# A change to a kernel

A Trainium2 kernel in raw Bass. Each change is traced through the code before it is run; then its result is given, and at the end why.

## The inputs

From the reference program:

~~~python
kernel_name = 'mk_flamingo_gated_d1_seqx_r8_3b58e6'
~~~

The reference program's inputs, by name, type and shape:

~~~text
x: float32 [8, 128, 512]
ctx_4096: float32 [8, 128, 512]
mask_BxSxS2_bk0: bool [8, 128, 128]
g_xattn: float32 [1]
g_ffn: float32 [1]
L0_xattn_position_bias: float32 [32, 128, 128]
L0_xattn_ln_weight: float32 [512]
L0_xattn_w_q: float32 [4096, 512]
L0_xattn_w_k: float32 [4096, 512]
L0_xattn_w_v: float32 [4096, 512]
L0_xattn_w_out: float32 [512, 4096]
L0_ffn_base_W: float32 [512, 512]
L0_ffn_gate_W: float32 [28, 512]
L0_ffn_lora_A: float32 [28, 8, 512]
L0_ffn_lora_B: float32 [28, 512, 8]
~~~

## The kernel

This version passes the check below. Parts that the changes do not touch are left out, as marked.

~~~python
from contextlib import ExitStack
import concourse.bass as bass
from concourse import mybir
F32 = mybir.dt.float32
F32R = mybir.dt.float32r
U8 = mybir.dt.uint8
U32 = mybir.dt.uint32
ALU = mybir.AluOpType
ACT = mybir.ActivationFunctionType
AX = mybir.AxisListType
P = 128
B, S, D = 8, 128, 512
H, DH = 32, 128
# ... lines 14 to 17 left out
T = B * S
C = D // P
HP = 2
NPH = H // HP
HALF = T // 2
UNITS = HP * 2
BU = B // 2
VC = B // 2
PROJ0 = 2 * UNITS + VC
PROJ = UNITS + VC
BANKS = 4
WQ, WK, WV, WO = range(4)
# ... lines 30 to 32 left out
ERH = ER // 2
G = B // 2
WARM = 9
LG = 256
NQ = NPH - 1
PRODUCTS = 7
POSTS = 5
# ... lines 40 to 42 left out
def build(nc, x, ctx_t, weights, bias, mask, g_x, g_f, ln_w, out):
    ctx = ExitStack()
    with ctx:
# ... lines 46 to 55 left out
        qt, kt = sb("qt", [P, HP, T]), sb("kt", [P, HP, T])
# ... lines 57 to 59 left out
        bias_sb = sb("bias_sb", [P, HP, S])
        comb = sb("comb", [P, HP, B, S])
        mask_u8 = sb("mask_u8", [P, B, S], U8)
        mask_add = sb("mask_add", [P, B, S])
        row_any = sb("row_any", [P, B])
        attn = sb("attn", [P, C * T])
        neg_max, row_sum, row_scale = (sb(n, [P, UNITS, BU]) for n in ("neg_max", "row_sum", "row_scale"))
# ... lines 67 to 80 left out
        score_ps = [bank(f"score_ps{i}") for i in range(2)]
        turn_ps, pv_ps = bank("turn_ps"), bank("pv_ps")
        proj_ps = [bank(f"proj_ps{i}") for i in range(BANKS)]
        q_spill = nc.dram_tensor("q_spill", (NPH, P, HP, T), F32, kind="Internal").ap()
        probs = attn[:, 0:UNITS * BU * S].rearrange("p (n b s) -> p n b s", n=UNITS, b=BU)
        probs_t = attn[:, UNITS * BU * S:].rearrange("p (t j b s) -> p t j b s", t=2, j=HP, b=BU)
# ... lines 87 to 100 left out
        ctx_raw = [t[:, i, :] for t in (qt, kt) for i in range(HP)]
        xn = comb[:, :, :, :].rearrange("p h (a b) s -> p (h a) (b s)", b=D // S)
        xf = v_sb[:, :, :].rearrange("p (i n) d -> p i (n d)", n=2)
        result = attn[:, 0:UNITS * D].rearrange("p (n d) -> p n d", n=UNITS)
        x_again = [w_raw[:, i // 2, (i % 2) * D:(i % 2 + 1) * D] for i in range(6)] + [qt[:, 0, i * D:(i + 1) * D] for i in range(2)]
        base_w = [w[:, 0:2, :].rearrange("p a (c n) -> p (a c) n", n=D) for w in (w_hi, w_lo)]
        lg_w = [w[:, 2, :].rearrange("p (c n) -> p c n", n=LG) for w in (w_hi, w_lo)]
        lb_w = [w[0:ERH, 3, :].rearrange("p (e n) -> p e n", n=D) for w in (w_hi, w_lo)]
        xn_ps = [score_ps[0], score_ps[1], turn_ps, pv_ps]
        at_last = (ct_hi, ct_lo)
# ... lines 111 to 119 stand in the diff
        def half(t):
            return slice(t * HALF, (t + 1) * HALF)
        def lg_ps(i):
            return (turn_ps, pv_ps)[i % G // 2][:, (i % 2) * LG:(i % 2 + 1) * LG]
        hgt_ps = proj_ps[3][0:ERH, :].rearrange("p (i e s) -> p i e s", i=2, e=2)
# ... lines 125 to 132 left out
        q_prod, q_copied, q_post, q_in = sem("q_prod"), sem("q_copied"), sem("q_post"), sem("q_in")
        q_stored = {k: sem(f"q_stored{k[0]}{k[1]}") for k in ((0, 0), (0, 1), (1, 0), (1, 1))}
        bias_in, mask_in, small_in = sem("bias_in"), sem("mask_in"), sem("small_in")
# ... lines 136 to 147 left out
        proj_done, proj_copied = sem("proj_done"), sem("proj_copied")
        scores_done, biased, max_done = sem("scores_done"), sem("biased"), sem("max_done")
        exp_done, scaled, probs_done = sem("exp_done"), sem("scaled"), sem("probs_done")
# ... lines 151 to 160 left out
        def _(sp):
            def load_w(k, p):
                sp.dma_start(w_raw[:, k, :], weights[p, k] if isinstance(p, int)
# ... lines 164 to 168 left out
            sp.dma_start(w_raw[:, WK, 0:WN // 2], weights[0, WK][:, 0:WN // 2]).then_inc(wk_half_in, 16)
            load_ctx(0, 0)
            load_ctx(1, 0)
            sp.dma_start(w_raw[:, WK, WN // 2:WN], weights[0, WK][:, WN // 2:WN]).then_inc(w_in[WK], 16)
# ... lines 173 to 181 left out
            sp.dma_start(lnw[:, :], ln_w.rearrange("(a n) -> a n", a=1).to_broadcast([P, D])).then_inc(small_in, 16)
            sp.dma_start(gates[:, 0:1], g_x.rearrange("(a n) -> a n", a=1).to_broadcast([P, 1])).then_inc(small_in, 16)
            sp.dma_start(gates[:, 1:2], g_f.rearrange("(a n) -> a n", a=1).to_broadcast([P, 1])).then_inc(small_in, 16)
            load_w(WQ, 0)
            sp.dma_start(mask_u8[:, :, :], mask.rearrange("b q k -> q b k")).then_inc(mask_in, 16)
            sp.dma_start(bias_sb[:, :, :], bias[0]).then_inc(bias_in, 16)
            sp.wait_ge(wv_half_lo, 1)
            for k in (WK, WV, WQ):
# ... lines 190 to 195 left out
            def store_q(i, j, t):
                to = q_spill[i + 1] if isinstance(i, int) else q_spill[bass.ds(i + 1, 1)].rearrange("a p j t -> p (a j) t")
                sp.dma_start(to[:, j, half(t)], q_buf[:, j, half(t)]).then_inc(q_stored[j, t], 16)
            load_forms(0)
            def q_phase(i):
                sp.wait_ge(q_copied, i * COPIES + 3)
                store_q(i, 0, 0)
                if not isinstance(i, int) or i < NQ - 1:
                    load_forms(i + 1)
                sp.wait_ge(q_post, i * POSTS + 2)
                store_q(i, 0, 1)
                sp.wait_ge(q_post, i * POSTS + 4)
                store_q(i, 1, 0)
                sp.wait_ge(q_post, i * POSTS + 5)
                store_q(i, 1, 1)
            q_phase(0)
            with sp.Fori(1, NQ - 1) as i:
                q_phase(i)
            sp.wait_ge(qs_lo, NQ * SF)
            load_w(WO, 0)
            q_phase(NQ - 1)
            def load_bias(p):
                sp.wait_ge(comb_done, p * HP)
                sp.dma_start(bias_sb[:, :, :], bias[p] if isinstance(p, int)
# ... lines 220 to 223 left out
            def load_q(p):
                sp.wait_ge(scores_done, p * UNITS)
                sp.dma_start(qt[:, :, :], q_spill[p] if isinstance(p, int)
                             else q_spill[bass.ds(p, 1)].rearrange("a p j t -> p (a j) t")).then_inc(q_in, 16)
            load_bias(1)
            for k in (WK, WV):
                refill(k, 2)
            refill(WO, 1)
            for s in q_stored.values():
                sp.wait_ge(s, 16 * NQ)
            with sp.Fori(1, LAST) as p:
                load_q(p)
                load_bias(p + 1)
                refill(WK, p + 2)
# ... lines 238 to 257 left out
        def _(pool):
# ... lines 259 to 265 left out
            def rest(k, p, hi=None, lo=None):
                hi, lo = (w_hi[:, k, :], w_lo[:, k, :]) if hi is None else (hi, lo)
                pool.wait_ge(w_hi_done[k], p + 1)
                pool.tensor_tensor(lo, w_raw[:, k, :], hi.bitcast(F32), ALU.subtract).then_inc(w_lo_done[k], 1)
            def add_mask(p):
                pool.wait_ge(bias_in, (p + 1) * 16)
                for j in range(HP):
                    if isinstance(p, int) and p == 0:
# ... lines 274 to 276 left out
                    pool.tensor_tensor(comb[:, j, :, :], mask_add[:, :, :],
                                       bias_sb[:, j:j + 1, :].to_broadcast([P, B, S]), ALU.add).then_inc(comb_done, 1)
# ... lines 279 to 281 left out
            pool.wait_ge(wv_half_hi, 1)
            pool.tensor_tensor(w_lo[:, WV, 0:WN // 2], w_raw[:, WV, 0:WN // 2], w_hi[:, WV, 0:WN // 2].bitcast(F32),
                               ALU.subtract).then_inc(wv_half_lo, 1)
            pool.wait_ge(pow_const, 1)
# ... lines 286 to 292 stand in the diff
                if not isinstance(i, int) or i:
                    pool.wait_ge(qs_hi, i * SF)
                    pool.wait_ge(qs_lo, i * SF)
                pool.tensor_tensor(s[0], wq_block(1, 0), wq_block(1, 1), ALU.add).then_inc(s_step, 1)
# ... lines 297 to 305 left out
            s_forms(0)
            rest_s(0, 0, 0)
            pool.wait_ge(t_hi_done, 2)
            pool.tensor_tensor(tf_lo[:, 3, :, :], t_raw[3], tf_hi[:, 3, :, :].bitcast(F32), ALU.subtract).then_inc(t_lo_pool, 1)
# ... lines 310 to 315 stand in the diff
                rest_s(i + 1, 1, 1)
                rest_s(i + 1, 2, 3)
                rest_s(i + 1, 3, 2)
            with pool.Fori(0, NQ - 1) as i:
                q_phase(i)
            pool.wait_ge(mask_in, 16)
            pool.tensor_scalar(mask_add[:, :, :], mask_u8[:, :, :], 1.0, -NEG, ALU.subtract, ALU.mult).then_inc(mask_done, 1)
            pool.wait_ge(mask_done, 1)
            add_mask(0)
            rest(WV, 1)
            rest(WO, 0)
            pool.wait_ge(w_hi_done[WQ], 2)
            pool.tensor_tensor(w_lo[:, WQ, :], w_raw[:, WQ, :], w_hi[:, WQ, :].bitcast(F32), ALU.subtract).then_inc(w_lo_done[WQ], 1)
            with pool.Fori(1, LAST) as p:
                add_mask(p)
                for k in (WK, WV):
                    rest(k, p + 1)
                rest(WO, p)
            add_mask(LAST)
            rest(WK, NPH)
            rest(WO, LAST, *wo_last)
            rest(WV, NPH)
            for g in range(2):
                inverse_root(3 + g, slice(g * G, (g + 1) * G), 1)
                if g == 0:
                    rest(WO, NPH)
        @block.scalar
        def _(act):
            def lead(k, p, hi=None):
                act.wait_ge(w_in[k], (p + 1) * 16)
                act.activation(w_hi[:, k, :] if hi is None else hi, w_raw[:, k, :], ACT.Copy).then_inc(w_hi_done[k], 1)
            def copy_proj(p, n, i, dst):
                act.wait_ge(proj_done, n + 1 if isinstance(p, int) and p == 0 else so_far(p) + (n + 1))
                act.activation(dst, proj_ps[i][:, :], ACT.Copy).then_inc(proj_copied, 1)
            def q_at(u):
                return qt[:, u % HP, half(u // HP)]
            def k_at(u):
                return kt[:, u % HP, half(u // HP)]
            def v_dst(m):
                return v_sb[:, 2 * m:2 * m + 2, :].rearrange("p b d -> p (b d)")
            def exps(a, u):
                act.wait_ge(max_done, a * UNITS + (u + 1))
                for i in range(BU):
                    e = act.activation(probs[:, u, i, :], probs[:, u, i, :], ACT.Exp,
                                       bias=neg_max[:, u, i:i + 1], accum_out=row_sum[:, u, i:i + 1])
                e.then_inc(exp_done, 1)
            def lead_at(a, u, hi=at_hi):
                act.wait_ge(pv_done, a * UNITS + (u + 1))
                act.activation(hi[:, u % HP, half(u // HP)], pv_bank(a, u)[:, :], ACT.Copy).then_inc(at_hi_done, 1)
# ... lines 365 to 378 left out
            act.activation(w_hi[:, WK, 0:WN // 2], w_raw[:, WK, 0:WN // 2], ACT.Copy).then_inc(wk_half_hi, 1)
            lead_ctx(0, 0)
            lead_ctx(1, 0)
            act.wait_ge(w_in[WK], 16)
            act.activation(w_hi[:, WK, WN // 2:WN], w_raw[:, WK, WN // 2:WN], ACT.Copy).then_inc(w_hi_done[WK], 1)
# ... lines 384 to 387 left out
            for m in range(2):
                copy_proj(0, m, m, k_at(m))
# ... lines 390 to 392 left out
            for m in range(2, UNITS):
                copy_proj(0, m, m, k_at(m))
            for m in range(2):
                copy_proj(0, UNITS + m, m, v_dst(m))
            act.wait_ge(small_in, 48)
            act.activation(tanh_g[:, :], gates[:, :], ACT.Tanh).then_inc(tanh_done, 1)
            lead(WQ, 0)
# ... lines 400 to 403 left out
            copy_proj(0, UNITS + 2, 2, v_dst(2))
            for i in range(G):
                raw_xt(i)
            copy_proj(0, UNITS + 3, 0, q_at(0))
            for i in range(G, B):
                lead_xt(i)
# ... lines 410 to 416 stand in the diff
            def lead_s(i, n):
                act.wait_ge(s_step, i * SF + (n + 1))
                act.activation(columns(w_hi, WO, n), columns(w_raw, WO, n), ACT.Copy).then_inc(qs_hi, 1)
            def lead_t(n):
# ... lines 421 to 437 stand in the diff
                act.activation(dst, ps[:, :], ACT.Copy).then_inc(q_copied, 1)
            def q_phase(i):
                first, last = (isinstance(i, int) and i == k for k in (0, NQ - 1))
                product(i, 1)
                if not first:
                    act.wait_ge(q_post, i * POSTS - 2)
                copy_product(i, s_copy, p1_ps)
                if first:
                    lead_t(1)
                elif not last:
                    lead_a(i + 1, 0, 0, 0)
                product(i, 2)
                if first:
                    act.wait_ge(t_lo_pool, 1)
                else:
# ... lines 453 to 460 stand in the diff
                product(i, 3)
                if first:
                    act.wait_ge(t_done, TF)
                else:
                    act.wait_ge(q_stored[0, 0], i * 16)
                copy_product(i, q_buf[:, 0, half(0)], p1_ps)
                if last:
                    return
                lead_a(i + 1, 1, 0, 1)
                product(i, 4)
                lead_a(i + 1, 2, 1, 1)
                product(i, 5)
                lead_s(i + 1, 1)
                product(i, 6)
                lead_s(i + 1, 3)
# ... lines 476 to 481 stand in the diff
            lead(WV, 1)
            product(NQ - 1, 7)
            lead(WO, 0)
            act.wait_ge(w_in[WQ], 16 * (NPH + 1))
            act.activation(w_hi[:, WQ, :], w_raw[:, WQ, :], ACT.Copy).then_inc(w_hi_done[WQ], 1)
            def iteration(p):
                a = p - 1
                def chunk(n):
# ... lines 490 to 497 stand in the diff
                chunk(3)
                lead(WK, p + 1)
                lead_at(a, 0)
                lead_at(a, 1)
                chunk(UNITS)
                if isinstance(p, int):
                    return
                chunk(UNITS + 1)
                lead_at(a, 2)
                lead_at(a, 3)
                chunk(UNITS + 2)
                chunk(UNITS + 3)
                lead(WV, p + 1)
                act.wait_ge(out_done, p * B)
                lead(WO, p)
            with act.Fori(1, LAST) as p:
                iteration(p)
            iteration(LAST)
            def last_v(m):
                copy_proj(LAST, UNITS + m, m, v_dst(m))
            exps(LAST, 0)
            last_v(1)
            exps(LAST, 1)
            lead_at(LAST - 1, 2)
# ... lines 522 to 534 stand in the diff
                if i >= G:
                    act.wait_ge(xf_turned, i - G + 1)
                act.activation(xf[:, i % G, :], acc[:, i, :], ACT.Identity, bias=shift[:, i:i + 1],
                               scale=root[:, 0, i:i + 1]).then_inc(xf_done, 1)
            def lead_xf(i):
                act.wait_ge(xf_turned, i + 1)
                act.activation(xt_hi[:, :, i * P:(i + 1) * P], score_ps[i % 2][:, :].rearrange("p (c s) -> p c s", c=C),
# ... lines 542 to 555 left out
            lead(WO, NPH)
# ... lines 557 to 567 left out
        def _(dve):
            steps = [0]
            def ordered(ins):
                steps[0] += 1
                ins.then_inc(dve_step, 1)
                dve.wait_ge(dve_step, steps[0])
            def refine(n, at, kinds):
                v, r, t = (b[:, 0:kinds, at] for b in (root_of, root, newton))
                dve.wait_ge(rstd0_done, n)
                ordered(dve.tensor_tensor(t, r, r, ALU.mult))
                ordered(dve.scalar_tensor_tensor(out=t, in0=t, scalar=-0.5, in1=v, op0=ALU.mult, op1=ALU.mult))
                ordered(dve.scalar_tensor_tensor(out=r, in0=t, scalar=1.5, in1=r, op0=ALU.add, op1=ALU.mult))
            def variances(at):
                for i in range(at.start, at.stop):
                    ordered(dve.bn_aggr(mean_var[:, i, :], stats[:, i, :]))
# ... lines 583 to 590 left out
            rest_w(WK, slice(0, WN // 2), wk_half_hi, wk_half_lo)
            rest_ctx(0, 0)
            rest_ctx(1, 0)
            rest_w(WK, slice(WN // 2, WN), w_hi_done[WK], w_lo_done[WK])
# ... lines 595 to 609 left out
            def x_variances(g):
                at, _ = group(g)
                ordered(variances(at))
                ordered(dve.reciprocal(newton[:, 1, at], root_of[:, 0, at]))
                ordered(dve.tensor_tensor(newton[:, 1, at], newton[:, 1, at], mean_var[:, at, 1], ALU.mult))
                dve.tensor_scalar(root_of[:, 1, at], newton[:, 1, at], EPS, None, ALU.add).then_inc(var_done, 1)
            def norm_x(g, tiles):
                def layer(i):
                    dve.tensor_scalar(acc[:, i, :], acc[:, i, :], mean_var[:, i, 0:1], root[:, 0, i:i + 1],
                                      ALU.subtract, ALU.mult).then_inc(acc_done, 1)
                layer(tiles[0])
                for i in tiles:
# ... lines 622 to 626 left out
                    dve.scalar_tensor_tensor(out=xn[:, i % G, :], in0=acc[:, i, :], scalar=root[:, 1, i:i + 1], in1=lnw[:, :],
                                             op0=ALU.mult, op1=ALU.mult).then_inc(xn_done, 1)
            first, second = group(0)[0], group(1)[0]
            x_stats(0)
            ordered(x_stats(1))
# ... lines 632 to 637 left out
            ordered(x_stats(3))
# ... lines 639 to 653 left out
            def rest_a(i, n, j, k):
                dve.wait_ge(qa_hi, i * AF + (n + 1))
                dve.tensor_tensor(columns(w_lo, WQ, n), wq_block(j, k), columns(w_hi, WQ, n).bitcast(F32),
                                  ALU.subtract).then_inc(qa_lo, 1)
            dve.wait_ge(xt_raw_done, B)
            t_form(0, b_block(0, 1), b_block(0, 0))
            dve.wait_ge(t_done, 1)
# ... lines 661 to 672 stand in the diff
                if j is not None and not (isinstance(i, int) and i == 0):
                    dve.wait_ge(q_stored[j, t], i * 16)
                dve.tensor_tensor(dst, ps, add, ALU.add).then_inc(q_post, 1)
            def q_phase(i):
                last = isinstance(i, int) and i == NQ - 1
                if not last:
                    rest_a(i + 1, 0, 0, 0)
                    rest_a(i + 1, 1, 0, 1)
                dve.wait_ge(q_copied, i * COPIES + 1)
                dve.wait_ge(t_lo_dve, 3) if isinstance(i, int) and i == 0 else dve.wait_ge(q_post, i * POSTS)
                post(i, 5, t_sum, p6_ps[:, :], s_copy)
                if not last:
                    rest_a(i + 1, 2, 1, 1)
                dve.wait_ge(q_post, i * POSTS + 1)
                post(i, 6, q_buf[:, 0, half(1)], p5_ps[:, :], t_sum, 0, 1)
                post(i, 7, v_sum, p6_ps[:, :], s_copy)
                dve.wait_ge(q_post, i * POSTS + 3)
                post(i, 4, q_buf[:, 1, half(0)], p2_ps[:, :], v_sum, 1, 0)
# ... lines 691 to 708 stand in the diff
            def normalise(a, u):
# ... lines 710 to 721 stand in the diff
                    for k in range(0, S, Q32):
                        tr = dve.transpose(probs_t[k:k + Q32, t, :, :, q:q + Q32].rearrange("k j b q -> k (j b) q"),
                                           probs[q:q + Q32, HP * t:HP * t + HP, :, k:k + Q32].rearrange("q j b k -> q (j b) k"))
                tr.then_inc(turn_copied, 1)
            def copy_turned(a, u):
                dve.wait_ge(turned, u + 1)
                dve.tensor_copy(probs_t[:, u // HP, u % HP, :, :], turn_ps[:, :].rearrange("p (b s) -> p b s", b=BU)).then_inc(turn_copied, 1)
            def rest_at(a, u, hi=at_hi, lo=at_lo):
                dve.wait_ge(at_hi_done, a * UNITS + (u + 1))
                to = (slice(0, P), u % HP, half(u // HP))
                dve.tensor_tensor(lo[to], pv_bank(a, u)[:, :], hi[to].bitcast(F32), ALU.subtract).then_inc(at_split, 1)
            def add_out(a, b):
# ... lines 734 to 759 stand in the diff
            dve.wait_ge(acc_done, B * LAST)
            def residual(i):
                dve.wait_ge(x2_in[i], 16)
                dve.scalar_tensor_tensor(out=acc[:, i, :], in0=acc[:, i, :], scalar=tanh_g[:, 0:1], in1=x_again[i],
                                         op0=ALU.mult, op1=ALU.add).then_inc(resid_done, 1)
            def last_out(i):
                dve.wait_ge(resid_done, i + 1)
                dve.wait_ge(out_done, (LAST - 1) * B + i + 1)
                dve.scalar_tensor_tensor(out=acc[:, i, :], in0=proj_ps[i % BANKS][:, :], scalar=tanh_g[:, 0:1],
                                         in1=acc[:, i, :], op0=ALU.mult, op1=ALU.add).then_inc(acc_done, 1)
            def statistics(i):
                dve.wait_ge(acc_done, B * LAST + i + 1)
                return dve.bn_stats(stats[:, i, :], acc[:, i, :])
            def second_norm(g):
                at = slice(g * G, (g + 1) * G)
                refine(3 + g, at, 1)
                dve.scalar_tensor_tensor(out=shift[:, at], in0=mean_var[:, at, 0], scalar=-1.0, in1=root[:, 0, at],
                                         op0=ALU.mult, op1=ALU.mult).then_inc(shift_done, 1)
            def best(g):
# ... lines 779 to 781 left out
                ordered(m)
# ... lines 783 to 786 left out
                ordered(m)
                ordered(dve.tensor_copy(top_f[:, at, :], top_i[:, at, :]))
            def gate(g):
                at = slice(g * G, (g + 1) * G)
                dve.wait_ge(e_gap_done, g + 1)
                ordered(dve.tensor_scalar(gate1[:, at], e_gap[:, at], 1.0, 1.0 / SCALING, ALU.add, ALU.mult))
                ordered(dve.reciprocal(gate1[:, at], gate1[:, at]))
                ordered(dve.tensor_tensor(gate2[:, at], gate1[:, at], e_gap[:, at], ALU.mult))
                for i in range(g * G, (g + 1) * G):
                    dve.tensor_scalar(pick1[:, i % G, :], expert_id[:, :], top_f[:, i, 0:1], gate1[:, i:i + 1], ALU.is_equal, ALU.mult)
                    m = dve.tensor_scalar(pick2[:, i % G, :], expert_id[:, :], top_f[:, i, 1:2], gate2[:, i:i + 1],
                                          ALU.is_equal, ALU.mult)
                ordered(m)
                ordered(dve.tensor_tensor(pick1[:, :, :], pick1[:, :, :], pick2[:, :, :], ALU.add))
                for i in range(g * G, (g + 1) * G):
                    if g:
                        dve.wait_ge(hg_turned, (i - G) // 2 + 1)
                    dve.tensor_tensor(hg[:, i % G, :].rearrange("p (e r) -> p e r", r=R),
                                      lg_ps(i)[:, 0:ER].rearrange("p (e r) -> p e r", r=R),
                                      pick1[:, i % G, :].unsqueeze(2).to_broadcast([P, E, R]), ALU.mult).then_inc(hg_done, 1)
# ... lines 807 to 810 left out
            def finish(i):
# ... lines 812 to 814 left out
                dve.scalar_tensor_tensor(out=result[:, i % UNITS, :], in0=proj_ps[i % 3][:, :], scalar=tanh_g[:, 1:2],
                                         in1=acc[:, i, :], op0=ALU.mult, op1=ALU.add).then_inc(final_done, 1)
            def last_rest(u):
                rest_at(LAST, u, *at_last)
            def out_and_statistics(i):
                last_out(i)
                return statistics(i)
# ... lines 822 to 850 stand in the diff
            second_norm(0)
            for i in range(5, B):
                residual(i)
            out_and_statistics(4)
            rest_xf(0)
            rest_xf(1)
            out_and_statistics(5)
            rest_xf(2)
            rest_xf(3)
            out_and_statistics(6)
            ordered(out_and_statistics(7))
# ... lines 862 to 881 left out
        def _(pe):
            def split_product(o, lhs, rhs, terms, each=None, start=True, stop=True):
                for n in range(terms):
                    if each:
                        each(n)
                    for m, (l, r) in enumerate(((0, 0), (1, 0), (0, 1))):
                        mm = pe.matmul(o, lhs(l, n), rhs(r, n), start=(start and n == 0 and m == 0),
                                       stop=(stop and n == terms - 1 and m == 2))
                return mm
            w2, xt2, ct2, at2 = (w_hi, w_lo), (xt_hi, xt_lo), (ct_hi, ct_lo), (at_hi, at_lo)
            def q_or_k(u, k, i, each=None):
                act2, j = (xt2, ct2)[k == WK], u % HP
                mm = split_product(proj_ps[i][:, :], lambda s, c: w2[s][:, k, c * HP * DH + j * DH:c * HP * DH + (j + 1) * DH],
                                   lambda s, c: act2[s][:, c, half(u // HP)], C, each)
                return mm
            def v_one(b, i, each=None):
                return split_product(proj_ps[i][:, (b % 2) * HP * DH:(b % 2 + 1) * HP * DH],
                                     lambda s, c: ct2[s][:, c, b * P:(b + 1) * P],
                                     lambda s, c: w2[s][:, WV, c * HP * DH:(c + 1) * HP * DH], C, each)
            def v_pair(m, i):
                v_one(2 * m, i)
# ... lines 903 to 913 stand in the diff
                pe.wait_ge(probs_done, a * UNITS + (u + 1))
                if u == 0:
                    pe.wait_ge(at_split, a * UNITS)
                for i in range(BU):
                    mm = pe.transpose(turn_ps[:, i * S:(i + 1) * S], probs[:, u, i, :], ident[:, :])
                mm.then_inc(turned, 1)
            def pv(a, u):
                j, t = u % HP, u // HP
                if isinstance(a, int) and a == LAST:
                    pe.wait_ge(turn_copied, LAST * 2 + (u + 1))
# ... lines 924 to 930 stand in the diff
                    mm = pe.matmul(pv_bank(a, u)[:, i * S:(i + 1) * S], v_sb[:, b, j * DH:(j + 1) * DH], probs_t[:, t, j, i, :],
                                   start=True, stop=True)
                mm.then_inc(pv_done, 1)
            def out_proj(p, b, opens=False):
                pe.wait_ge(at_split, p * UNITS - (HP if b < BU else 0))
                if b < BANKS:
                    pe.wait_ge(proj_copied, so_far(p) + (UNITS + b + 1))
                else:
                    pe.wait_ge(acc_done, p * B + (b + 1 - BANKS))
                mm = split_product(proj_ps[b % BANKS][:, :], lambda s, j: at2[s][:, j, b * P:(b + 1) * P],
                                   lambda s, j: w2[s][:, WO, j * D:(j + 1) * D], HP, stop=not opens)
                mm.then_inc(first_share if opens else out_done, 1)
            def last_out(b):
                pe.wait_ge(at_split, NPH * UNITS - (HP if b < BU else 0))
                mm = split_product(proj_ps[b % BANKS][:, :], lambda s, j: at_last[s][:, j, b * P:(b + 1) * P],
                                   lambda s, j: wo_last[s][:, j * D:(j + 1) * D], HP, start=False)
                mm.then_inc(out_done, 1)
            def turn_xn(i):
# ... lines 949 to 952 left out
                for c in range(C):
                    mm = pe.transpose(xn_ps[i % G][:, c * P:(c + 1) * P], xn[:, i % G, c * P:(c + 1) * P], ident[:, :])
                mm.then_inc(xt_turned, 1)
            def k_pieces(t):
                def wait(c):
                    if t == 0 and c == 0:
                        pe.wait_ge(wk_half_lo, 1)
                    if t == 0 and c == 2:
                        pe.wait_ge(w_lo_done[WK], 1)
# ... lines 962 to 964 left out
            for _ in range(WARM):
                pe.matmul(score_ps[0][:, 0:P], ident[:, :], ident[:, :], start=True, stop=True)
            for t in range(2):
                wait = k_pieces(t)
                for c in range(C):
                    wait(c)
                    for j in range(HP):
                        o = proj_ps[t * HP + j][:, :]
                        at = slice(c * HP * DH + j * DH, c * HP * DH + (j + 1) * DH)
                        for n, (l, r) in enumerate(((0, 0), (1, 0), (0, 1))):
                            mm = pe.matmul(o, w2[l][:, WK, at], ct2[r][:, c, half(t)], start=(c == 0 and n == 0), stop=(c == C - 1 and n == 2))
                        if c == C - 1:
                            mm.then_inc(proj_done, 1)
# ... lines 978 to 982 left out
            for m in range(3):
                pe.wait_ge(proj_copied, m + 1)
# ... lines 985 to 988 left out
                v_one(2 * m + 1, m).then_inc(proj_done, 1)
            turn_xn(2)
            turn_xn(3)
            pe.wait_ge(proj_copied, UNITS)
# ... lines 993 to 995 left out
            pe.wait_ge(proj_copied, UNITS + 1)
            q_or_k(0, WQ, 0).then_inc(proj_done, 1)
# ... lines 998 to 1003 left out
            pe.wait_ge(proj_copied, UNITS + 2)
            q_or_k(1, WQ, 1, turn_rows).then_inc(proj_done, 1)
            pe.wait_ge(proj_copied, UNITS + 3)
            pe.wait_ge(xt_lo_done, B)
            q_or_k(2, WQ, 2).then_inc(proj_done, 1)
            pe.wait_ge(proj_copied, UNITS + 4)
            q_or_k(3, WQ, 0).then_inc(proj_done, 1)
            v_one(7, 3).then_inc(proj_done, 1)
# ... lines 1012 to 1017 left out
            def product(o, w, x, start):
                for c in range(2):
                    for m, (l, r) in enumerate(((0, 0), (1, 0), (0, 1))):
                        mm = pe.matmul(o[:, :], w[l][:, c, :], x[r][:, c, :], start=(start and c == 0 and m == 0),
                                       stop=(c == 1 and m == 2), skip_group_check=not start)
                mm.then_inc(q_prod, 1)
            def q_phase(i):
                first = isinstance(i, int) and i == 0
                pe.wait_ge(qa_lo, i * AF + 1)
                pe.wait_ge(proj_copied, UNITS + 5) if first else pe.wait_ge(q_copied, i * COPIES)
                product(p1_ps, A11, B11, True)
                pe.wait_ge(qs_lo, i * SF + 1)
                if first:
                    pe.wait_ge(t_lo_dve, 1)
                    pe.wait_ge(proj_copied, UNITS + 7)
                else:
                    pe.wait_ge(q_post, i * POSTS - 3)
# ... lines 1035 to 1041 left out
                else:
                    pe.wait_ge(q_post, i * POSTS - 1)
                product(p2_ps, A22, T4, True)
                pe.wait_ge(qs_lo, i * SF + 2)
                if first:
                    pe.wait_ge(t_lo_dve, 2)
                    pe.wait_ge(proj_copied, PROJ0)
                else:
                    pe.wait_ge(q_post, i * POSTS - 2)
# ... lines 1051 to 1057 left out
                pe.wait_ge(q_post, i * POSTS + 1)
                product(p6_ps, S3, T3, False)
            q_phase(0)
            with pe.Fori(1, NQ - 1) as i:
                q_phase(i)
            q_phase(NQ - 1)
            def iteration(p):
                a = p - 1
                def chunk(n):
                    if n < BANKS:
                        pe.wait_ge(acc_done, (p - 1) * B + (B - BANKS + n + 1))
                    else:
                        pe.wait_ge(proj_copied, so_far(p) + (n - BANKS + 1))
                    if n == 0:
                        pe.wait_ge(w_lo_done[WK], p + 1)
                    if n == UNITS:
                        pe.wait_ge(w_lo_done[WV], p + 1)
                    if n < UNITS:
# ... lines 1076 to 1097 stand in the diff
                pv(a, 2)
                pv(a, 3)
                pe.wait_ge(w_lo_done[WO], p)
                for b in range(B):
                    out_proj(p, b)
                pe.wait_ge(q_in, p * 16)
            with pe.Fori(1, LAST) as p:
                iteration(p)
            chunk = iteration(LAST)
            pe.wait_ge(proj_copied, so_far(LAST) + UNITS)
# ... lines 1108 to 1138 stand in the diff
            def turn_xf(i):
                pe.wait_ge(xf_done, i + 1)
                if i >= 2:
                    pe.wait_ge(xf_lo_done, i - 1)
                for c in range(C):
                    mm = pe.transpose(score_ps[i % 2][:, c * P:(c + 1) * P], xf[:, i % G, c * P:(c + 1) * P], ident[:, :])
                mm.then_inc(xf_turned, 1)
# ... lines 1146 to 1164 left out
            def turn_hg(n):
# ... lines 1166 to 1168 left out
                for i in range(2):
                    for e in range(2):
                        mm = pe.transpose(hgt_ps[:, i, e, :], hg[:, (2 * n + i) % G, e * ERH:(e + 1) * ERH], ident[:, :])
                mm.then_inc(hg_turned, 1)
            def lora(i):
                pe.wait_ge(hg_lo_done, i // 2 + 1)
                o = proj_ps[i % 3][:, :]
                for e in range(2):
                    for m, (l, r) in enumerate(((0, 0), (1, 0), (0, 1))):
                        mm = pe.matmul(o, (hgt_hi, hgt_lo)[l][:, i % 2, e, :], lb_w[r][:, e, :], start=False, stop=(e == 1 and m == 2))
                mm.then_inc(ffn_done, 1)
            last_out(4)
            turn_xf(0)
            turn_xf(1)
            last_out(5)
            turn_xf(2)
            turn_xf(3)
            for k in (WQ, WK, WV):
                pe.wait_ge(w_lo_done[k], NPH + 1 if k != WQ else 2)
            last_out(6)
            last_out(7)
# ... lines 1190 to 1218 left out
def kernel(**inputs):
# ... lines 1220 to 1226 left out
    for k, name in ((WQ, "w_q"), (WK, "w_k"), (WV, "w_v")):
# ... lines 1228 to 1237 left out
    arrays = {
# ... lines 1239 to 1241 left out
        "bias": np.ascontiguousarray(a["L0_xattn_position_bias"].reshape(NPH, HP, S, S).transpose(0, 2, 1, 3)),
# ... lines 1243 to 1247 left out
    out = nc.dram_tensor("out", (B, S, D), F32, kind="ExternalOutput").ap()
# ... lines 1249 to 1251 left out
~~~

## The check

Each version is built for the chip and then run in the instruction-level simulator with its race detector on. The run must end, and the outputs must be finite and agree with the reference within bounds. A version can fail by a data race, a semaphore race, a deadlock, NaN or inf, wrong values, a read of memory that it has not written, or a refusal by the build. The simulator fills memory that was never written with NaN and refuses most reads of bytes that still belong to an earlier tile.

## Change 1, to the kernel above

~~~diff
--- before.py
+++ after.py
@@ -111,9 +111,11 @@
         wo_last = (ct_hi[:, HP, :], ct_lo[:, HP, :])
         LAST = NPH - 1
         def pv_bank(a, u):
-            if isinstance(a, int):
-                return pv_ps if a == LAST else (pv_ps, turn_ps)[u % 2]
-            return (pv_ps, turn_ps, score_ps[0], score_ps[1])[u]
+            if isinstance(a, int) and a >= LAST - 1:
+                return pv_ps if a == LAST else (turn_ps, pv_ps)[u % 2]
+            return (turn_ps, pv_ps, score_ps[0], score_ps[1])[u]
+        def score_bank(a, u):
+            return score_ps[u % 2] if isinstance(a, int) and a == LAST else (turn_ps, pv_ps, score_ps[0], score_ps[1])[u]
         def so_far(p):
             return PROJ0 + (p - 1) * PROJ
         p1_ps, p2_ps, p5_ps, p6_ps = proj_ps[1], proj_ps[2], proj_ps[0], proj_ps[3]
@@ -286,7 +288,6 @@
             for g in range(2):
                 inverse_root(g + 1, slice(g * G, (g + 1) * G), 2)
             rest(WQ, 0)
-            rest(WK, 1)
             def s_forms(i):
                 s = [columns(w_raw, WO, n) for n in range(SF)]
                 pool.wait_ge(w_in[WQ], i * 16 + 32)
@@ -310,6 +311,7 @@
             rest_s(0, 1, 1)
             rest_s(0, 2, 3)
             rest_s(0, 3, 2)
+            rest(WK, 1)
             def q_phase(i):
                 s_forms(i + 1)
                 rest_s(i + 1, 0, 0)
@@ -410,7 +412,6 @@
             copy_proj(0, UNITS + 4, 1, q_at(1))
             for i in range(G, B):
                 raw_xt(i)
-            lead(WK, 1)
             def lead_a(i, n, j, k):
                 act.wait_ge(w_in[WQ], i * 16 + 32)
                 act.activation(columns(w_hi, WQ, n), wq_block(j, k), ACT.Copy).then_inc(qa_hi, 1)
@@ -421,17 +422,17 @@
                 act.wait_ge(t_done, (1, 2, 4, 3)[n])
                 act.activation(tf_hi[:, n, :, :], t_raw[n], ACT.Copy).then_inc(t_hi_done, 1)
             lead_s(0, 0)
+            copy_proj(0, UNITS + 5, 2, q_at(2))
+            lead_t(0)
             lead_s(0, 1)
+            act.wait_ge(proj_done, PROJ0 - 1)
+            lead_a(0, 0, 0, 0)
+            lead_t(3)
+            lead_a(0, 1, 0, 1)
+            copy_proj(0, UNITS + 6, 0, q_at(3))
+            lead_a(0, 2, 1, 1)
             lead_s(0, 3)
             lead_s(0, 2)
-            copy_proj(0, UNITS + 5, 2, q_at(2))
-            lead_t(0)
-            act.wait_ge(proj_done, PROJ0 - 1)
-            lead_a(0, 0, 0, 0)
-            copy_proj(0, UNITS + 6, 0, q_at(3))
-            lead_t(3)
-            lead_a(0, 1, 0, 1)
-            lead_a(0, 2, 1, 1)
             def product(i, n):
                 act.wait_ge(q_prod, i * PRODUCTS + n)
             def copy_product(i, dst, ps):
@@ -453,8 +454,8 @@
                     act.wait_ge(q_post, i * POSTS)
                 copy_product(i, w_copy, p5_ps)
                 if first:
+                    copy_proj(0, PROJ0 - 1, 3, v_dst(3))
                     lead_t(2)
-                    copy_proj(0, PROJ0 - 1, 3, v_dst(3))
                     lead_a(1, 0, 0, 0)
                 if not last:
                     lead_s(i + 1, 0)
@@ -476,6 +477,7 @@
                 product(i, 7)
                 lead_s(i + 1, 2)
             q_phase(0)
+            lead(WK, 1)
             with act.Fori(1, NQ - 1) as i:
                 q_phase(i)
             q_phase(NQ - 1)
@@ -490,8 +492,8 @@
                     copy_proj(p, n, n % BANKS, k_at(n) if n < UNITS else v_dst(n - UNITS))
                 exps(a, 0)
                 exps(a, 1)
+                exps(a, 2)
                 chunk(0)
-                exps(a, 2)
                 exps(a, 3)
                 chunk(1)
                 chunk(2)
@@ -522,13 +524,13 @@
             lead_at(LAST - 1, 3)
             last_v(2)
             last_v(3)
+            exps(LAST, 2)
             lead(WO, LAST, wo_last[0])
+            exps(LAST, 3)
             lead_at(LAST, 0, at_last[0])
-            exps(LAST, 2)
+            lead_at(LAST, 1, at_last[0])
+            lead_at(LAST, 2, at_last[0])
             lead(WV, NPH)
-            lead_at(LAST, 1, at_last[0])
-            exps(LAST, 3)
-            lead_at(LAST, 2, at_last[0])
             lead_at(LAST, 3, at_last[0])
             def norm_xf(i):
                 act.wait_ge(shift_done, i // G + 1)
@@ -661,12 +663,12 @@
             t_form(1, b_block(1, 1), t_raw[0])
             dve.wait_ge(t_done, 2)
             t_form(3, b_block(1, 0), t_raw[1])
+            rest_a(0, 0, 0, 0)
             rest_t(0, 1)
+            rest_a(0, 1, 0, 1)
+            rest_a(0, 2, 1, 1)
             t_form(2, b_block(1, 1), b_block(0, 1))
-            rest_a(0, 0, 0, 0)
-            rest_a(0, 1, 0, 1)
             rest_t(1, 3)
-            rest_a(0, 2, 1, 1)
             rest_t(2, 4)
             def post(i, n, dst, ps, add, j=None, t=None):
                 dve.wait_ge(q_prod, i * PRODUCTS + n)
@@ -691,18 +693,18 @@
                 dve.wait_ge(q_copied, i * COPIES + 2)
                 post(i, 2, q_buf[:, 1, half(1)], w_copy, v_sum, 1, 1)
             q_phase(0)
+            dve.wait_ge(mask_in, 16)
+            ordered(dve.tensor_reduce(row_any[:, :], mask_u8[:, :, :], AX.X, ALU.max))
             with dve.Fori(1, NQ - 1) as i:
                 q_phase(i)
             q_phase(NQ - 1)
-            dve.wait_ge(mask_in, 16)
-            ordered(dve.tensor_reduce(row_any[:, :], mask_u8[:, :, :], AX.X, ALU.max))
-            for s in q_stored.values():
-                dve.wait_ge(s, 16 * NQ)
             def add_bias(a, u):
                 j, t = u % HP, u // HP
                 dve.wait_ge(scores_done, a * UNITS + (u + 1))
+                if isinstance(a, int) and a == 0:
+                    dve.wait_ge(q_stored[u // 2, u % 2], 16 * NQ)
                 dve.wait_ge(comb_done, a * HP + (j + 1))
-                dve.tensor_tensor(probs[:, u, :, :], score_ps[u % 2][:, :].rearrange("p (b s) -> p b s", b=BU),
+                dve.tensor_tensor(probs[:, u, :, :], score_bank(a, u)[:, :].rearrange("p (b s) -> p b s", b=BU),
                                   comb[:, j, t * BU:(t + 1) * BU, :], ALU.add).then_inc(biased, 1)
                 dve.wait_ge(biased, a * UNITS + (u + 1))
                 dve.tensor_reduce(neg_max[:, u, :], probs[:, u, :, :], AX.X, ALU.max, negate=True).then_inc(max_done, 1)
@@ -710,12 +712,12 @@
                 t = u // HP
                 dve.wait_ge(exp_done, a * UNITS + (u + 1))
                 dve.reciprocal(row_scale[:, u, :], row_sum[:, u, :]).then_inc(scaled, 1)
-                dve.wait_ge(scaled, a * (2 * UNITS) + (2 * u + 1))
-                dve.tensor_tensor(row_scale[:, u, :], row_scale[:, u, :], row_any[:, t * BU:(t + 1) * BU],
-                                  ALU.mult).then_inc(scaled, 1)
-                dve.wait_ge(scaled, a * (2 * UNITS) + (2 * u + 2))
-                dve.tensor_tensor(probs[:, u, :, :], probs[:, u, :, :],
-                                  row_scale[:, u, :].unsqueeze(2).to_broadcast([P, BU, S]), ALU.mult).then_inc(probs_done, 1)
+                dve.wait_ge(scaled, a * UNITS + (u + 1))
+                for i in range(BU):
+                    b = t * BU + i
+                    n = dve.tensor_scalar(probs[:, u, i, :], probs[:, u, i, :], row_scale[:, u, i:i + 1], row_any[:, b:b + 1],
+                                          ALU.mult, ALU.mult)
+                n.then_inc(probs_done, 1)
             def turn_probs(a, t):
                 dve.wait_ge(probs_done, a * UNITS + (HP * t + HP))
                 for q in range(0, S, Q32):
@@ -734,26 +736,32 @@
                 dve.wait_ge(out_done, a * B + (b + 1))
                 dve.tensor_tensor(acc[:, b, :], proj_ps[b % BANKS][:, :], acc[:, b, :], ALU.add).then_inc(acc_done, 1)
             def iteration(a):
-                for u in range(UNITS):
-                    add_bias(a, u)
+                last = isinstance(a, int) and a == LAST - 1
+                add_bias(a, 0)
+                add_bias(a, 1)
+                add_bias(a, 2)
                 normalise(a, 0)
                 normalise(a, 1)
+                add_bias(a, 3)
                 turn_probs(a, 0)
                 normalise(a, 2)
                 normalise(a, 3)
-                if isinstance(a, int):
-                    add_bias(a + 1, 0)
-                    add_bias(a + 1, 1)
+                if last:
+                    add_bias(LAST, 0)
+                    add_bias(LAST, 1)
+                    rest_at(a, 0)
+                    rest_at(a, 1)
                 turn_probs(a, 1)
+                if last:
+                    return
                 rest_at(a, 0)
                 rest_at(a, 1)
-                if isinstance(a, int):
-                    return
                 rest_at(a, 2)
                 rest_at(a, 3)
                 for b in range(B):
                     add_out(a, b)
-            with dve.Fori(0, LAST - 1) as a:
+            iteration(0)
+            with dve.Fori(1, LAST - 1) as a:
                 iteration(a)
             iteration(LAST - 1)
             dve.wait_ge(tanh_done, 1)
@@ -822,29 +830,28 @@
             def rest_xf(i):
                 rest_xt(i, xf_hi_done, xf_lo_done, score_ps)
             normalise(LAST, 0)
+            normalise(LAST, 1)
             rest_at(LAST - 1, 2)
             rest_at(LAST - 1, 3)
             add_bias(LAST, 2)
-            normalise(LAST, 1)
+            add_bias(LAST, 3)
             copy_turned(LAST, 0)
             residual(0)
-            last_rest(0)
             copy_turned(LAST, 1)
             normalise(LAST, 2)
+            last_rest(0)
             residual(1)
-            add_bias(LAST, 3)
+            normalise(LAST, 3)
+            copy_turned(LAST, 2)
             last_rest(1)
             residual(2)
-            normalise(LAST, 3)
-            copy_turned(LAST, 2)
+            copy_turned(LAST, 3)
+            last_rest(2)
             residual(3)
             out_and_statistics(0)
-            last_rest(2)
-            last_out(1)
-            copy_turned(LAST, 3)
-            statistics(1)
+            last_rest(3)
+            out_and_statistics(1)
             out_and_statistics(2)
-            last_rest(3)
             ordered(out_and_statistics(3))
             variances(first).then_inc(var_done, 1)
             residual(4)
@@ -903,11 +910,11 @@
                 v_one(2 * m + 1, i).then_inc(proj_done, 1)
             def scores(a, u):
                 j, t = u % HP, u // HP
-                if u >= 2:
+                if isinstance(a, int) and a == LAST and u >= 2:
                     pe.wait_ge(biased, a * UNITS + (u - 1))
                 for i in range(BU):
                     b = t * BU + i
-                    mm = pe.matmul(score_ps[u % 2][:, i * S:(i + 1) * S], qt[:, j, b * S:(b + 1) * S], kt[:, j, b * S:(b + 1) * S],
+                    mm = pe.matmul(score_bank(a, u)[:, i * S:(i + 1) * S], qt[:, j, b * S:(b + 1) * S], kt[:, j, b * S:(b + 1) * S],
                                    start=True, stop=True)
                 mm.then_inc(scores_done, 1)
             def turn(a, u):
@@ -924,7 +931,7 @@
                     pe.wait_ge(at_split, a * UNITS + u)
                 else:
                     pe.wait_ge(turn_copied, a * 2 + (t + 1))
-                    if isinstance(a, int) and u >= 2:
+                    if isinstance(a, int) and a == LAST - 1 and u >= 2:
                         pe.wait_ge(at_split, a * UNITS + (u - 1))
                 for i in range(BU):
                     b = t * BU + i
@@ -1076,22 +1083,21 @@
                         q_or_k(n, WK, n).then_inc(proj_done, 1)
                     else:
                         v_pair(n - UNITS, n % BANKS)
-                scores(a, 0)
-                scores(a, 1)
+                for u in range(UNITS):
+                    scores(a, u)
                 pe.wait_ge(q_copied, NQ * COPIES)
-                pe.wait_ge(q_post, NQ * POSTS)
+                pe.wait_ge(q_post, NQ * POSTS - 3)
                 chunk(0)
-                scores(a, 2)
-                scores(a, 3)
                 chunk(1)
+                pe.wait_ge(q_post, NQ * POSTS - 1)
                 chunk(2)
                 chunk(3)
                 chunk(UNITS)
+                if isinstance(p, int):
+                    return chunk
                 pe.wait_ge(proj_copied, so_far(p))
                 pv(a, 0)
                 pv(a, 1)
-                if isinstance(p, int):
-                    return chunk
                 chunk(UNITS + 1)
                 chunk(UNITS + 2)
                 chunk(UNITS + 3)
@@ -1108,31 +1114,34 @@
             pe.wait_ge(q_in, LAST * 16)
             scores(LAST, 0)
             scores(LAST, 1)
+            pe.wait_ge(proj_copied, so_far(LAST))
+            pv(LAST - 1, 0)
+            pv(LAST - 1, 1)
             chunk(UNITS + 1)
             chunk(UNITS + 2)
             chunk(UNITS + 3)
             pv(LAST - 1, 2)
             pv(LAST - 1, 3)
+            scores(LAST, 2)
+            scores(LAST, 3)
             pe.wait_ge(w_lo_done[WO], LAST)
             out_proj(LAST, 0, True)
             turn(LAST, 0)
-            scores(LAST, 2)
             out_proj(LAST, 1, True)
             pe.wait_ge(proj_copied, so_far(LAST) + PROJ)
             pv(LAST, 0)
             turn(LAST, 1)
-            scores(LAST, 3)
+            out_proj(LAST, 2, True)
             pv(LAST, 1)
-            out_proj(LAST, 2, True)
+            turn(LAST, 2)
             out_proj(LAST, 3, True)
-            turn(LAST, 2)
+            pv(LAST, 2)
+            turn(LAST, 3)
             pe.wait_ge(w_lo_done[WO], NPH)
             last_out(0)
-            pv(LAST, 2)
             last_out(1)
-            turn(LAST, 3)
+            pv(LAST, 3)
             last_out(2)
-            pv(LAST, 3)
             last_out(3)
             for b in range(BANKS, B):
                 out_proj(LAST, b, True)
~~~

### Trace

1. Hunks in order.
 - `pv_bank`, new `score_bank`: banks turn_ps, pv_ps, score_ps[0], score_ps[1].
 - Pool: `rest(WK, 1)` moves from before `s_forms(0)` to after `rest_s(0, 3, 2)`.
 - ACT: `lead(WK, 1)` moves from before `lead_s(0, 0)` to after `q_phase(0)`. The first lead_s, lead_t, lead_a and copy_proj calls are reordered, and so are copy_proj(PROJ0 - 1) and lead_t(2).
 - ACT iteration: exps(a, 2) precedes chunk(0). The tail's exps and lead_at calls are reordered.
 - DVE: rest_a, rest_t and t_form are reordered. The row_any reduction moves after q_phase(0). The q_stored waits go into `add_bias`.
 - DVE `normalise`: one tensor_scalar per batch, `scaled` counted once per unit.
 - DVE iteration and tail reordered, with iteration(0) peeled.
 - PE: biased wait only at LAST, the at_split wait in `pv`'s else branch only at LAST - 1, four scores up front, q_post thresholds lowered, tail reordered.

2. Score banks. In the loop, `scores(a, u)` and `pv(a, u)` share bank u. `pv` waits on turn_copied, which `turn_probs(a, 0)` raises on DVE after add_bias(a, 0) to add_bias(a, 3), so every score has been read. The next `scores(a+1, u)` follows out_proj, whose `pe.wait_ge(at_split, p * UNITS - ...)` reaches the full p*UNITS for b >= BU. Each rest_at in turn waits on at_hi_done. Both readers of the bank are therefore finished.

3. Does `scores(LAST, 0)` overwrite score_ps[0] before add_bias(LAST-1, 2) reads it? PE first waits for proj_copied so_far(LAST)+UNITS. ACT copies chunk 3 only after exps(a, 3), which waits max_done a*UNITS+4. That count comes after add_bias(a, 3), so the read is over.

4. kt under the earlier projection: k_at(0) is copied after exps(a, 0..2), and k_at(1), k_at(2), k_at(3) after exps(a, 3). exps(a, 3) implies scores_done for all four units. No overwrite before the read.

5. PE thresholds on q_post. The DVE post order per phase reads p6, p5, p6, p2, then no PSUM. chunk(0) writes proj_ps[0] = p5_ps, last read by post 2, which NQ*POSTS-3 covers. chunk(1) writes p1_ps, read only by ACT, covered by q_copied NQ*COPIES. chunk(2) and chunk(3) write p2 and p6, last read by posts 4 and 3, covered by NQ*POSTS-1. The lowered counts fit.

6. `normalise`: reciprocal raises scaled by 1 and the wait is a*UNITS+(u+1), so for a=0, u=0..3 the values are 1..4, and for a=1, u=0 the value is 5. Both pointer scalars of tensor_scalar come from `sb(...)` with no other dtype named, so they share one dtype, as the Trainium skill's "VectorE: DVE Perf Modes" page demands of two [P, 1] scalars. row_any is written in an `ordered` op that waits for mask_in first. The operands are legal.

7. q_stored waits: unit u of probs spans columns 512u to 512u+511 of attn, and the key (u//2, u%2) names q_buf[j, half(t)]. The definition of q_buf is in lines left out. For a=0 all four semaphores are waited on before turn_probs writes probs_t, and iteration(0) is peeled so that `isinstance(a, int) and a == 0` holds. Nothing printed contradicts the mapping.

8. The moved WK pair, Pool side. `rest(WK, 1)` runs `pool.wait_ge(w_hi_done[k], p + 1)`, that is w_hi_done[WK] >= 2. Pool's order is now s_forms(0), rest_s(0, ...), rest(WK, 1), then the Fori whose trip 0 runs s_forms(1).

9. The moved WK pair, ACT side. The first printed increment of w_hi_done[WK] is on the startup activation of the upper half (value 1); the first half raises wk_half_hi instead. The second is `lead(WK, 1)` (value 2), now placed after `q_phase(0)`. The question is whether ACT's q_phase(0) can finish while Pool stands in rest(WK, 1).

10. ACT q_phase(0) has last = False, since i = 0 and NQ - 1 = 14. After `copy_product(i, w_copy, p5_ps)` it reaches `if not last: lead_s(i + 1, 0)`, so lead_s(1, 0). This runs `act.wait_ge(s_step, i * SF + (n + 1))`, which is s_step >= SF + 1.

11. s_step is raised in `s_forms`, once per form (the first is printed as `.then_inc(s_step, 1)`; the others lie in lines left out). The wait values i*SF + 1..SF give SF increments per call. After s_forms(0) the value is SF. SF+1 needs s_forms(1), which Pool issues only inside its Fori, behind rest(WK, 1).

12. Could an extra increment in the unprinted part of s_forms or rest_s rescue this? The ACT wait for block 1 exists so that w_raw's WO columns hold the forms of block 1, and only s_forms(1) writes those. An extra increment would also shift every later threshold of the passing version. The same holds for w_hi_done[WK]: a hidden second increment would let rest(WK, 1) meet the wrong one in the version before, where lead(WK, 1) supplied the 2.

13. The cycle is then: Pool at w_hi_done[WK] >= 2 waits for ACT's lead(WK, 1). ACT is inside q_phase(0) at s_step >= SF+1 and waits for Pool's s_forms(1). Each engine runs its own stream in program order, and a semaphore wait in that stream holds everything behind it. The value stays at 1 on one side and SF on the other. In the version before, both halves of the pair stood ahead of block 0, so Pool was through rest(WK, 1) before it owed s_forms(1).

14. Can ACT stop even earlier? The reordered startup has lead_t(0) before lead_s(0, 1), and lead_t(3) (t_done 3) after lead_a(0, 0). On DVE the third t_form follows t_done 2 directly and precedes rest_a(0, 0), so t_done reaches 3. lead_t(2) needs t_done 4, from t_form(2), which stands after rest_a(0, 2); that needs qa_hi 3, from lead_a(0, 2), issued before q_phase(0). ACT gets through these.

15. Tail, briefly. PE scores(LAST, 2) waits for biased LAST*UNITS+1, supplied by add_bias(LAST, 0), which DVE issues before turn_probs(a, 1). DVE rest_at(a, 0) needs ACT lead_at(a, 0) and PE pv(LAST-1, 0), which follows scores(LAST, 1) and needs only turn_probs(a, 0). No second cycle appears there.

16. Weighing: the bank, count and operand changes hold on the printed lines. The WK pair does not. Pool and ACT block each other during the first Q product phase on every schedule, before any output is written. The forecast is a deadlock.

Verdict before the run: it deadlocks (chance of passing: 3 in 100).

### Result

The version deadlocked.

~~~text
DeadlockException: Deadlock detected!
simulate(): machine quiescent with 20 timeline(s) still parked — deadlock:
  Core 0: ACT waits for PL, PL waits for ACT.
  The program has branches, so an instruction said to be still to come may never run.
  Core 0: ACT is stuck at I-524 (Activation, kernel.py:420): s_step (Sem126) is 4 and must be >= 5. PL I-319 (TensorTensor, kernel.py:297) would add 1, but comes 6 instructions after I-302, whe
~~~

## Trying a fix

Steps 8 to 13 found this: `s_step` at 4 against 5 is ACT's `lead_s(1, 0)`, owed by PL I-319; the cut message stops before Pool's wait. Peeling Pool's first trip supplies `s_forms(1)` before `rest(WK, 1)` and keeps ACT's delayed `lead(WK, 1)`.

~~~diff
--- before.py
+++ after.py
@@ -312,5 +312,4 @@
             rest_s(0, 2, 3)
             rest_s(0, 3, 2)
-            rest(WK, 1)
             def q_phase(i):
                 s_forms(i + 1)
@@ -319,5 +318,7 @@
                 rest_s(i + 1, 2, 3)
                 rest_s(i + 1, 3, 2)
-            with pool.Fori(0, NQ - 1) as i:
+            q_phase(0)
+            rest(WK, 1)
+            with pool.Fori(1, NQ - 1) as i:
                 q_phase(i)
             pool.wait_ge(mask_in, 16)
~~~

Pool's `q_phase(0)` serves every `lead_s(1, n)` of ACT's `q_phase(0)`; ACT then issues `lead(WK, 1)`, and Pool's `rest(WK, 1)` passes before `s_forms(2)` is owed. The trips still total NQ - 1, so no count shifts. The peel passes a plain 1 to `s_forms` and `rest_s`, whose bodies are partly left out. The larger risk is a second fault in the reordered tail or the per-unit `q_stored` waits, which rest on the unprinted place of `q_buf`. Chance of passing: 84 in 100.

The patched version passed the check.

The run confirms that peeling Pool's first trip removes the cycle, and no second fault showed; the patched version was not run on a chip. The patch cures the fault. It gives up Pool's early `rest(WK, 1)`, which now follows the block 1 forms, and keeps ACT's later `lead(WK, 1)`. Putting `lead(WK, 1)` back ahead of ACT's `q_phase(0)` would also break the cycle. No run tested any other hunk alone.

## Why change 1 failed

The rule comes from the code: each engine meets its waits in program order. In the first kernel both halves of the WK pair stood before block 0, so Pool was through `rest(WK, 1)` before ACT needed the forms of block 1.

A chip would hang as well (not run). The waits are unsatisfiable in the program itself, a cause of hangs that the Trainium skill's "Debugging Trainium Hangs" page lists.

The trace in hindsight. The forecast of a deadlock was right, and steps 8 to 13 decided it. Steps 11 and 12 reasoned about increments of `s_step` in left-out lines; the reported value of 4 agrees with SF increments from `s_forms(0)`. Step 7 rested partly on the unseen definition of `q_buf`. The patched version differs from the failing one only in Pool's peeled first trip and the place of `rest(WK, 1)`. It therefore carries the bank reuse, lower `q_post` counts, `normalise` counts, per-unit `q_stored` waits and reordered tail of steps 2 to 7 and 15, and the reordered startup of step 14; the simulator reported no fault in them together.

To carry over. When a producer and its consumer on two engines are both moved later, check what each engine must still issue for the other between the old and new places: here Pool's wait for `lead(WK, 1)` preceded `s_forms(1)`, which ACT needed before it could reach `lead(WK, 1)`.
